# A change to a kernel

A Trainium2 kernel in Tile. Each change is traced through the code before it is run; then its result is given, and at the end why.

## The inputs

From the reference program:

~~~python
kernel_name = 'mk_adaln_ffn_d1_seqx_r4_e95f4a'
_drawn_inputs = setup_inputs
def setup_inputs(seed: int=0):
    np.random.seed(seed)
    _w = jnp.asarray
    def _rec_inputs():
        import jax
        import jax.numpy as jnp
        _rk = jax.random.key(seed)
        x = -7.109e-05 + 0.9999 * jax.random.normal(jax.random.fold_in(_rk, 1), (64, 64, 1024), jnp.float32)
        _lenS = 64 - jax.random.randint(jax.random.fold_in(_rk, 7), (64,), 0, max(1, 64 // 4) + 1, jnp.int32)
        _lenS2 = 64 - jax.random.randint(jax.random.fold_in(_rk, 8), (64,), 0, max(1, 64 // 4) + 1, jnp.int32)
        itok_B_0_15 = jax.random.randint(jax.random.fold_in(_rk, 11), (64,), 0, 16, jnp.int32)
        return (x, itok_B_0_15)
    x, itok_B_0_15 = _rec_inputs()
    def _L0_cond_setup():
        import jax, jax.numpy as jnp
        import numpy as np
        B, C, T = (64, 64, 1024)
        S, D = (16, 64)
        key = jax.random.key(seed)
        k1, k2, k3 = jax.random.split(key, 3)
        x = jax.random.normal(k1, (B, C, T), dtype=jnp.float32)
        condition = jax.random.randint(k2, (B,), 0, S, dtype=jnp.int64)
        bound = float(np.sqrt(6.0 / C))
        weights = jax.random.uniform(k3, (S, C, D), dtype=jnp.float32, minval=-bound, maxval=bound)
        return {'x': x, 'condition': condition, 'weights': weights}
    _L0_cond_all = _L0_cond_setup()
    _L0_cond_in = {k: v for k, v in _L0_cond_all.items() if k in ('weights',)}
    del _L0_cond_all
    def _L0_ffn_setup():
        import jax, jax.numpy as jnp
        import numpy as np
        BATCH, SEQ, D = (2, 512, 1024)
        K, TOPK, RANK = (64, 16, 16)
        ALPHA = 32.0
        SCALING = ALPHA / RANK
        key = jax.random.key(seed)
        k1, k2, k3, k4 = jax.random.split(key, 4)
        x = jax.random.normal(k1, (BATCH, SEQ, D), dtype=jnp.float32)
        A = jax.random.normal(k2, (K, RANK, D), dtype=jnp.float32) * 0.02
        B = jax.random.normal(k3, (K, D, RANK), dtype=jnp.float32) * 0.02
        Wr = jax.random.normal(k4, (K, D), dtype=jnp.float32) * 0.02
        return {'x': x, 'A': A, 'B': B, 'Wr': Wr}
    _L0_ffn_all = _L0_ffn_setup()
    _L0_ffn_in = {k: v for k, v in _L0_ffn_all.items() if k in ('A', 'B', 'Wr')}
    del _L0_ffn_all
    return {'x': x, 'itok_B_0_15': itok_B_0_15, 'L0_cond_weights': _L0_cond_in['weights'], 'L0_ffn_A': _L0_ffn_in['A'], 'L0_ffn_B': _L0_ffn_in['B'], 'L0_ffn_Wr': _L0_ffn_in['Wr']}
def setup_inputs(seed=0):
    import zlib
    import numpy as np
    out = dict(_drawn_inputs(seed))
    spreads = {}
    factors = {}
    for name, (base, spread) in spreads.items():
        noise = np.random.default_rng([zlib.crc32(name.encode()), seed]).standard_normal(out[name].shape)
        drawn = base * np.exp(spread * noise) if base else spread * noise
        out[name] = jnp.asarray(drawn.astype(out[name].dtype))
    for name, factor in factors.items():
        out[name] = (out[name] * factor).astype(out[name].dtype)
    return out
~~~

## The kernel

This version passes the check below. Lines that stand in the diff are not repeated here, as marked.

~~~python
from contextlib import ExitStack
import concourse.bass as bass
import concourse.tile as tile
from concourse import mybir
from concourse.bass import ds, ts
from concourse.masks import make_identity
from concourse._compat import with_exitstack
F32 = mybir.dt.float32
I32 = mybir.dt.int32
AF = mybir.ActivationFunctionType
ALU = mybir.AluOpType
PSUM = bass.MemoryType.PSUM
P = 128
BANK = 512
TOPK = 16
SCALING = 2.0
TAKEN = -3.0e38
TPG = 4
# ... lines 19 to 25 stand in the diff
    tc: tile.TileContext,
    x: bass.AP,
    x_t: bass.AP,
    cond: bass.AP,
    cw: bass.AP,
    a_t: bass.AP,
    b_t: bass.AP,
    wr_t: bass.AP,
    out: bass.AP,
):
    nc = tc.nc
# ... lines 37 to 43 stand in the diff
    HT = T // 2
    assert 2 * C == P and C == D and KR == T and HT == BANK == CH * P and TOPK == 16
    assert 2 * K == P and NT % TPG == 0
    const = ctx.enter_context(tc.tile_pool(name="const", bufs=1))
    blocks = ctx.enter_context(tc.tile_pool(name="blocks", bufs=1))
# ... lines 49 to 62 stand in the diff
    def sub(o, a, b):
        nc.vector.tensor_tensor(o, a, b, ALU.subtract)
    xq = {}
    def load_x(g: int, i: int, j: int, queue=nc.sync):
# ... lines 67 to 73 stand in the diff
        return t
    cond_b = const.tile([P, B], I32)
    load_x(0, 0, 0, nc.scalar)
    a11 = load_block("a11", a_t, 0, 0, apool, 2)
    nc.scalar.dma_start(cond_b, cond.to_broadcast([P, B]))
    load_x(0, 1, 0)
    a21 = load_block("a21", a_t, 1, 0, apool)
# ... lines 81 to 87 stand in the diff
    b22 = load_block("b22", b_t, 1, 1, bpool)
    b11 = load_block("b11", b_t, 0, 0, bpool)
    b21 = load_block("b21", b_t, 1, 0, bpool)
    row_i = const.tile([P, 1], I32)
    nc.gpsimd.iota(row_i, [[0, 1]], base=0, channel_multiplier=1)
    row = const.tile([P, 1], F32)
    nc.vector.tensor_copy(row[:C], row_i[:C])
    nc.vector.tensor_scalar(row[C:], row_i[C:], float(C), None, ALU.subtract)
    idx = const.tile([P, NT], I32)
    for j in range(2):
        h = slice(j * C, (j + 1) * C)
        nc.vector.tensor_scalar(
            idx[h],
            cond_b[h].rearrange("p (n j) -> p n j", j=2)[:, :, j],
            float(C),
            row[h],
            ALU.mult,
            ALU.add,
# ... lines 106 to 115 stand in the diff
        w_st = small.tile([P, TPG, D], F32, tag="w_st", name=f"w_st_{g}")
        for i in range(TPG):
            n = g * TPG + i
            nc.gpsimd.indirect_dma_start(
                out=w_st[:, i, :],
                out_offset=None,
                in_=cw,
                in_offset=bass.IndirectOffsetOnAxis(ap=idx[:, n : n + 1], axis=0),
            )
        ws[g] = w_st
    gather(0)
    hb = {
        (i, j): blocks.tile([P, CH, HN], F32, name=f"hb{i}{j}") for i in range(2) for j in range(2)
    }
# ... lines 130 to 136 stand in the diff
                nc.tensor.matmul(
                    s[e, h, :],
                    lhsT=wr_sb[:, c, :],
                    rhs=xq[g, c // CH, h][:, c % CH, :],
                    start=(h == 0 and c < 2),
# ... lines 142 to 169 stand in the diff
    def route_top(st):
        g, scs = st["g"], st["sc"]
        top = small.tile([P, TPG, 16], F32, tag="tops", name=f"tops_{g}", bufs=1)
        neg = small.tile([P, TPG], F32, tag="negs", name=f"negs_{g}", bufs=1)
        e = small.tile([P, TPG, K], F32, tag="es", name=f"es_{g}", bufs=1)
        total = small.tile([P, TPG], F32, tag="totals", name=f"totals_{g}", bufs=1)
        inv = small.tile([P, TPG], F32, tag="invs", name=f"invs_{g}", bufs=1)
        for i in range(TPG):
            nc.vector.max(top[:, i, 0:8], scs[:, i, :])
        nc.vector.tensor_scalar(neg, top[:, :, 0], -1.0, None, ALU.mult)
        st.update(top=top, neg=neg, e=e, total=total, inv=inv)
    def exps(st, *tiles):
        for i in tiles:
            nc.scalar.activation(
                st["e"][:, i, :],
                st["sc"][:, i, :],
                AF.Exp,
                bias=st["neg"][:, i : i + 1],
                scale=1.0,
            )
    def rest(st, *tiles):
        g, top, e, total, inv = (st[k] for k in ("g", "top", "e", "total", "inv"))
        for i in tiles:
            left = small.tile([P, K], F32, tag="left", name=f"left_{g}_{i}", bufs=1)
            left2 = small.tile([P, K], F32, tag="left2", name=f"left2_{g}_{i}", bufs=1)
            nc.vector.match_replace(
                out=left,
                in_to_replace=top[:, i, 0:8],
                in_values=st["sc"][:, i, :],
                imm_value=TAKEN,
            )
            nc.vector.max(top[:, i, 8:16], left)
            nc.vector.match_replace(
                out=left2, in_to_replace=top[:, i, 8:16], in_values=left, imm_value=TAKEN
            )
            nc.vector.scalar_tensor_tensor(
                e[:, i, :],
                left2,
                TAKEN,
                e[:, i, :],
                ALU.is_le,
                ALU.mult,
                accum_out=total[:, i : i + 1],
            )
            if i + 1 == TPG:
                nc.vector.reciprocal(inv, total)
                nc.vector.tensor_scalar(inv, inv, SCALING, None, ALU.mult)
    def scaled(st):
        st["g2"] = []
        for i in range(TPG):
            g2 = small.tile([P, 2, K], F32, tag=f"g2_{i}", name=f"g2_{st['g']}_{i}", bufs=1)
            nc.scalar.activation(
                g2,
                st["e"][:, i, :].unsqueeze(1).to_broadcast([P, 2, K]),
                AF.Copy,
                scale=st["inv"][:, i : i + 1],
# ... lines 226 to 235 stand in the diff
        for c in range(CH):
            for s in range(2):
                for b in range(2):
                    r = slice(b * C, (b + 1) * C)
# ... lines 240 to 246 stand in the diff
                        )
        def tokens(t):
            return t.rearrange("p c (s b d) -> p c s b d", s=2, b=2)
        g_ij = tokens(gg[:, ts(i, HN)].unsqueeze(1).to_broadcast([P, CH, HN]))
        for b in range(2):
            nc.vector.tensor_tensor(
                tokens(hb[j, i])[:, :, :, b, :], zp[b], g_ij[:, :, :, b, :], ALU.mult
            )
    def left_sums(l):
        l11, l12, l21, l22 = l[0, 0], l[1, 0], l[0, 1], l[1, 1]
        ops = {"p1": l11, "p2": l12, "p4": l22}
        def tile_of(p):
            ops[p] = extra.tile([P, CH, HN], F32, tag="ex", name=f"sum_{p}")
            return ops[p]
        def s3():
            sub(l21, l11, l21)
            ops["p7"] = l21
        def s2():
            sub(tile_of("p6"), l22, ops["p7"])
        def s1():
            add(tile_of("p5"), ops["p6"], l11)
        def s4():
            sub(tile_of("p3"), l12, ops["p6"])
        def s1_s2():
            add(tile_of("p5"), l21, l22)
            sub(tile_of("p6"), ops["p5"], l11)
        return ops, {"s1": s1, "s2": s2, "s3": s3, "s4": s4, "s1_s2": s1_s2}
    LEAVES = ("p1", "p2", "p3", "p6", "p4", "p7", "p5")
    STAY = ("p1", "p2", "p3", "p5")
    RAW = ("p1", "p2", "p3")
    ORDER = {
        "h": ("p1", "p2", "p4", "p6", "p7", "p5", "p3"),
        "o": ("p1", "p7", "p4", "p6", "p5", "p2", "p3"),
    }
    FIRST = {
# ... lines 282 to 287 stand in the diff
    for k in "ho":
# ... lines 289 to 307 stand in the diff
        if k == "o":
            steps = [
                step(sub, "p5", q12, q11),
                step(sub, "p6", q22, "p5"),
                step(sub, "p4", q21, "p6"),
                step(sub, "p7", q22, q12),
            ]
            return steps if j in RAW else [raw] + steps
        stay.update({(k, j, "p1"): q11, (k, j, "p2"): q21, (k, j, "p3"): q22, (k, j, "p5"): q12})
        return [
            step(sub, "p7", q22, q12),
            lambda: sub(q12, q12, q11),
            step(sub, "p6", q22, q12),
            step(sub, "p4", q21, "p6"),
        ]
    parents, to_fetch, ring, stay = [], [], [], {}
    def order_of_use():
        for n in range(len(parents) + 1):
            for p in LEAVES:
                m = n - 1 if p in ("p3", "p4") else n
                if 0 <= m < len(parents):
                    par = parents[m]
                    if par["level"] == 2 and (par["kind"] == "o" or p not in STAY):
                        to_fetch.append((par["kind"], par["j"], p))
# ... lines 332 to 338 stand in the diff
        if (k, j, p) in stay:
            return stay[k, j, p]
# ... lines 341 to 366 stand in the diff
            )
        def both():
            for s in range(2):
                par["bank"][s] = acc.tile([P, BANK], F32, tag="acc", name=f"{kind}_{g}_{j}_{s}")
            for c in range(CH):
# ... lines 372 to 382 stand in the diff
            sub(t2, t1, l11)
            sub(t3, l11, l21)
            sub(t4, l12, t2)
            par["leaf"] = dict(p1=l11, p2=l12, p3=t4, p4=l22, p5=t1, p6=t2, p7=t3)
        def mm(bank, p, first):
            w, v = weights(kind, j, p), par["leaf"][p]
            for c in range(2):
# ... lines 390 to 396 stand in the diff
                )
            if (kind, j, p) not in stay:
                fetch()
        par.update(begin=begin, half=half, both=both, prepare=prepare, mm=mm)
        return par
    def run(par, before, after, hooks):
        two = par and par["level"] == 2
# ... lines 404 to 414 stand in the diff
        def third():
            before["mm"](before["bank"]["x"], "p3", False)
            nc.scalar.copy(before["q"][0][1], before["bank"]["x"])
        def fourth():
            before["mm"](before["bank"]["w"], "p4", False)
            part(before, 1, 0, "w", "a")
        if par:
            par["begin"]()
        if two:
            par["mm"](bank("x"), "p1", True)
            copied("r1")
            par["mm"](bank("y"), "p2", True)
            part(par, 0, 0, "y", "r1")
        elif par and hooks["both"]:
            par["both"]()
        elif par:
            par["half"](0)
        if tail:
            third()
        if two:
            par["mm"](par["bank"]["x"], "p6", False)
            copied("a")
        if tail:
            fourth()
        for f in hooks["mid"]:
            f()
        if after and after["level"] == 2:
            after["prepare"]()
        for f in hooks["late"]:
            f()
        if two:
            par["mm"](bank("w"), "p7", True)
            par["mm"](par["bank"]["x"], "p5", False)
            copied("b")
            part(par, 1, 1, "w", "b")
# ... lines 450 to 456 stand in the diff
        o, q = st["os"][0, 1], par["q"]
        for s, k, v in ((0, 0, q[0][0]), (1, 1, q[1][1]), (0, 1, par["val"]["b"]), (1, 0, par["val"]["a"])):
            add(o[:, s, ts(k, HALF)], o[:, s, ts(k, HALF)], v)
        z = acc.tile([P, HALF], F32, tag="acc", name="last_z")
        for s, k, p, b, queue in ((0, 1, "p3", z, nc.sync), (1, 0, "p4", par["bank"]["w"], nc.scalar)):
            par["mm"](b, p, p == "p3")
            add(o[:, s, ts(k, HALF)], b, o[:, s, ts(k, HALF)])
# ... lines 464 to 503 stand in the diff
                x[ds((g * TPG + 2 * i) * P, 2 * P), ts(j, BANK)].rearrange("(s p) t -> p s t", p=P),
            )
    def o_parents(st, order, levels, whole):
        g = st["g"]
        m_ = {}
        def into(i, j, t, last=False):
            o = st["os"][i, j]
            add(o, o, t)
            if last:
                nc.sync.dma_start(
                    out[ds((g * TPG + 2 * i) * P, 2 * P), ts(j, BANK)].rearrange(
                        "(s p) t -> p s t", p=P
                    ),
# ... lines 517 to 526 stand in the diff
                elif j == "p2":
                    into(0, 0, m, True)
                    late()
                elif j == "p6":
                    add(m_["p1"], m_["p1"], m)
# ... lines 532 to 537 stand in the diff
                elif j == "p5":
                    assert {"p6", "p7"} <= m_.keys()
                    add(m, m, m_["p1"])
                    into(1, 1, m, True)
                    late()
                else:
                    into(0, 1, m, True)
            return f
        return [
# ... lines 547 to 568 stand in the diff
    def at(n, when, f, *args):
        hooks[n][when].append(lambda: f(*args))
    def x_operands(st):
        l = {(i, j): xq[st["g"], i, j] for i in range(2) for j in range(2)}
        st["x_ops"], st["x_sums"] = left_sums(l)
    def h_operands(st):
        st["h_ops"], st["h_sums"] = left_sums(hb)
    def sums(st, which, *steps):
        for s in steps:
            st[which][s]()
    def a_sums(which):
        t1, t2, t3, t4 = a12, at2, at3, at4
        if which == 1:
            sub(t1, a12, a11)
        elif which == 2:
            sub(t2, a22, t1)
        elif which == 3:
            sub(t3, t2, a11)
        else:
            sub(t4, a21, t2)
    def b_sums(which):
        if which == 1:
            sub(b12, b12, b11)
        elif which == 2:
            sub(bt2, b22, b12)
        elif which == 3:
            sub(bt3, bt2, b11)
        else:
            sub(b21, b21, bt2)
    def steps_of(lst, n):
        for _ in range(n):
            if lst:
                lst.pop(0)()
    b_steps = [
# ... lines 603 to 614 stand in the diff
            fetch()
    st, nxt = sts[0], sts[1]
    h, o = st["h"], st["o"]
    x_operands(st)
    a_sums(1)
    sums(st, "x_sums", "s1_s2")
    a_sums(2)
    at(h + 1, "mid", a_sums, 3)
    at(h + 1, "end", scores_t, st)
    at(h + 1, "end", sums, st, "x_sums", "s3")
    at(h + 2, "mid", turn, st)
    at(h + 2, "mid", a_sums, 4)
    at(h + 2, "end", scores, st)
    at(h + 3, "mid", route_top, st)
    at(h + 3, "mid", sums, st, "x_sums", "s4")
    at(h + 3, "end", exps, st, 0, 1, 2, 3)
    at(h + 4, "mid", rest, st, 0, 1, 2, 3)
    at(h + 4, "end", scaled, st)
    at(h + 4, "end", b_sums, 1)
    at(h + 5, "mid", gates, st)
    at(h + 5, "mid", gated, st, 0, 0)
    at(h + 5, "end", b_sums, 2)
    at(h + 6, "mid", b_sums, 3)
    at(h + 6, "end", h_operands, st)
    at(o, "mid", gated, st, 1, 0)
    at(o, "mid", sums, st, "h_sums", "s3")
    at(o, "end", gated, st, 1, 1)
    at(o, "end", sums, st, "h_sums", "s2")
    at(o + 1, "mid", gated, st, 0, 1)
    at(o + 2, "mid", sums, st, "h_sums", "s1")
    at(o + 3, "mid", sums, st, "h_sums", "s4")
    at(o + 4, "mid", b_sums, 4)
    for k, n in ((h + 4, 2), (h + 5, 5), (h + 6, 1), (o + 1, 4), (o + 3, 4), (o + 5, 4)):
        at(k, "end", steps_of, a_steps, n)
    for k, n in ((h + 6, 4), (o, 1), (o + 1, 3), (o + 2, 6), (o + 3, 3), (o + 4, 5), (o + 5, 2)):
# ... lines 650 to 696 stand in the diff
        after = parents[n + 1] if n + 1 < len(parents) else None
        run(par, parents[n - 1] if n else None, after, hooks[n])
    finish(parents[-1], sts[-1])
_OUT = (64, 64, 1024)
def kernel(x, itok_B_0_15, L0_cond_weights, L0_ffn_A, L0_ffn_B, L0_ffn_Wr):
    import numpy as np
    import concourse.bacc as bacc
    from concourse.bass_utils import run_bass_kernel_spmd
# ... lines 705 to 718 stand in the diff
    nc = bacc.Bacc("TRN2", target_bir_lowering=False, num_devices=1)
    arrays, args = {}, []
    for name, a in laid.items():
        a = np.ascontiguousarray(a)
        arrays[f"in_{name}_dram"] = a
        args.append(
            nc.dram_tensor(
                f"in_{name}_dram", a.shape, mybir.dt.from_np(a.dtype), kind="ExternalInput"
            ).ap()
        )
    out = nc.dram_tensor("out_dram", (B * C, T), F32, kind="ExternalOutput").ap()
    with tile.TileContext(nc) as tc:
        kernel_body(tc, *args, out)
    r = run_bass_kernel_spmd(nc, [arrays], core_ids=[0])
    return r.results[0]["out_dram"].reshape(_OUT)
~~~

## The check

Each version is built for the chip and then run in the instruction-level simulator with its race detector on. The run must end, and the outputs must be finite and agree with the reference within bounds. A version can fail by a data race, a semaphore race, a deadlock, NaN or inf, wrong values, a read of memory that it has not written, or a refusal by the build. The simulator fills memory that was never written with NaN and refuses most reads of bytes that still belong to an earlier tile. Tile gives a tile its slot at its first write; tiles of one tag take their slots in the order in which the code first writes them, while other ready work may be reordered; a deadlock over slots is found when the kernel is built.

## Change 1, to the kernel above

~~~diff
--- before.py
+++ after.py
@@ -19,7 +19,8 @@
 CH = 4
 HN = TPG * P // 2
 HALF = BANK // 2
-RING = 14
+RING = 13
+KC = 16
 @with_exitstack
 def kernel_body(
     ctx: ExitStack,
@@ -37,7 +38,7 @@
     N, T = x.shape
     B = cond.shape[1]
     C, D = N // B, cw.shape[1]
-    KR = a_t.shape[1] * a_t.shape[4]
+    KR = b_t.shape[0] * b_t.shape[3] * b_t.shape[2]
     K = wr_t.shape[1]
     NT = N // P
     NG = NT // TPG
@@ -49,14 +50,13 @@
     extra = ctx.enter_context(tc.tile_pool(name="extra", bufs=3))
     xp = ctx.enter_context(tc.tile_pool(name="xp", bufs=1))
     small = ctx.enter_context(tc.tile_pool(name="small", bufs=2))
-    mp = ctx.enter_context(tc.tile_pool(name="mp", bufs=5))
-    rp = ctx.enter_context(tc.tile_pool(name="rp", bufs=4))
-    acc = ctx.enter_context(tc.tile_pool(name="acc", bufs=7, space=PSUM))
-    ps_s = ctx.enter_context(tc.tile_pool(name="ps_s", bufs=1, space=PSUM))
+    rp = ctx.enter_context(tc.tile_pool(name="rp", bufs=3))
+    acc = ctx.enter_context(tc.tile_pool(name="acc", bufs=8, space=PSUM))
     ctx.enter_context(tc.manual_schedule())
     apool = ctx.enter_context(tc.tile_pool(name="apool", bufs=1, side="right"))
     first_group = ctx.enter_context(ExitStack())
     bpool = first_group.enter_context(tc.tile_pool(name="bpool", bufs=1, side="right"))
+    mp0 = first_group.enter_context(tc.tile_pool(name="mp0", bufs=5, side="right"))
     bsum = first_group.enter_context(tc.tile_pool(name="bsum", bufs=4, side="right"))
     def add(o, a, b):
         nc.vector.tensor_tensor(o, a, b, ALU.add)
@@ -67,7 +67,7 @@
         t = xq[g, i, j] = xp.tile([P, CH, HN], F32, tag=f"x{i}{j}", name=f"x_{g}_{i}{j}")
         queue.dma_start(t, x_t[g, i, j])
     def load_block(name, src, r, c, pool, parts=1):
-        t = pool.tile([P, CH, BANK], F32, name=name)
+        t = pool.tile(src.shape[2:], F32, name=name)
         for k in range(parts):
             s = ts(k, CH // parts)
             nc.sync.dma_start(t[:, s, :], src[r, c][:, s, :])
@@ -81,7 +81,7 @@
     load_x(0, 0, 1)
     load_x(0, 1, 1)
     a12 = load_block("a12", a_t, 0, 1, apool)
-    wr_sb = const.tile([P, 2 * CH, K], F32)
+    wr_sb = bpool.tile([P, 2 * CH, K], F32, name="wr_sb")
     nc.sync.dma_start(wr_sb, wr_t.rearrange("(c p) k -> p c k", p=P))
     a22 = load_block("a22", a_t, 1, 1, apool)
     b12 = load_block("b12", b_t, 0, 1, bpool)
@@ -106,10 +106,10 @@
         )
     ident = const.tile([P, P], F32)
     make_identity(nc, ident)
-    idle = ps_s.tile([P, P], F32, tag="s", name="idle")
+    idle = acc.tile([P, P], F32, tag="acc", name="idle")
     for _ in range(10):
         nc.tensor.matmul(idle, lhsT=ident, rhs=ident, start=True, stop=True)
-    two_i = const.tile([P, K], F32)
+    two_i = bpool.tile([P, K], F32, name="two_i")
     nc.vector.tensor_tensor(two_i, ident[:, 0:K], ident[:, K:P], ALU.add)
     ws = {}
     def gather(g: int):
@@ -130,7 +130,7 @@
     gg = blocks.tile([P, TPG * P], F32, name="gg")
     def scores_t(st):
         g = st["g"]
-        s = ps_s.tile([P, 2, HN], F32, tag="s", name=f"st_{g}")
+        s = acc.tile([P, 2, HN], F32, tag="acc", name=f"st_{g}")
         for h in range(2):
             for c in range(2 * CH):
                 e = slice((c % 2) * K, (c % 2 + 1) * K)
@@ -142,28 +142,42 @@
                     stop=(c >= 2 * CH - 2),
                     skip_group_check=True,
                 )
-        st_sb = small.tile([P, 2 * HN], F32, tag="st_sb", name=f"st_sb_{g}", bufs=1)
+        st_sb = bpool.tile([P, 2 * HN], F32, tag="st_sb", name=f"st_sb_{g}")
         nc.scalar.copy(st_sb, s.rearrange("p h n -> p (h n)"))
         st["st"] = st_sb
     def turn(st):
         g = st["g"]
-        sp = ps_s.tile([P, TPG, K], F32, tag="s", name=f"sp_{g}")
+        sp = acc.tile([P, TPG, K], F32, tag="acc", name=f"sp_{g}")
         for i in range(TPG):
             nc.tensor.matmul(
                 sp[:, i, :], lhsT=st["st"][:, ts(i, P)], rhs=two_i, start=True, stop=True
             )
-        zr = small.tile([P, TPG, K], F32, tag="zr", name=f"zr_{g}", bufs=1)
+        zr = bpool.tile([P, TPG, K], F32, tag="zr", name=f"zr_{g}")
         nc.scalar.copy(zr, sp)
         st["zr"] = zr
     def scores(st):
         g = st["g"]
-        sw = ps_s.tile([P, TPG, K], F32, tag="s", name=f"sw_{g}")
+        sw = acc.tile([P, TPG, K], F32, tag="acc", name=f"sw_{g}")
         for i in range(TPG):
             for j in range(2):
                 r = slice(j * C, (j + 1) * C)
-                nc.tensor.matmul(
-                    sw[r, i, :], lhsT=ws[g][r, i, :], rhs=st["zr"][r, i, :], start=True, stop=True
-                )
+                if "zr" in st:
+                    nc.tensor.matmul(
+                        sw[r, i, :],
+                        lhsT=ws[g][r, i, :],
+                        rhs=st["zr"][r, i, :],
+                        start=True,
+                        stop=True,
+                    )
+                    continue
+                for k in range(2):
+                    nc.tensor.matmul(
+                        sw[r, i, ts(k, K // 2)].rearrange("p (d k) -> p d k", d=2),
+                        lhsT=ws[g][r, i, :],
+                        rhs=halves(st["z"][i // 2, k])[r, i % 2, :, HALF:],
+                        start=True,
+                        stop=True,
+                    )
         scs = small.tile([P, TPG, K], F32, tag="sc", name=f"sc_{g}", bufs=1)
         nc.scalar.copy(scs, sw)
         st["sc"] = scs
@@ -226,10 +240,12 @@
             )
             st["g2"].append(g2)
     def gates(st):
-        gp = ps_s.tile([P, TPG, P], F32, tag="s", name=f"gp_{st['g']}")
+        gp = acc.tile([P, TPG, P], F32, tag="acc", name=f"gp_{st['g']}")
         for i in range(TPG):
             nc.tensor.transpose(gp[:, i, :], st["g2"][i].rearrange("p a k -> p (a k)"), ident)
         nc.scalar.copy(gg.rearrange("p (i n) -> p i n", n=P), gp)
+    def halves(m):
+        return m.rearrange("p s (d k) -> p s d k", d=2)
     def gated(st, i, j):
         g, z = st["g"], st["z"].pop((i, j))
         zp = [acc.tile([P, CH, 2, D], F32, tag="acc", name=f"zp_{g}_{i}{j}_{b}") for b in range(2)]
@@ -240,7 +256,7 @@
                     for e in range(2):
                         nc.tensor.matmul(
                             zp[b][e * D : (e + 1) * D, c, s, :],
-                            lhsT=z[r, s, ds(c * P + e * D, D)],
+                            lhsT=halves(z)[r, s, c // 2, ds(c % 2 * P + e * D, D)],
                             rhs=ws[g][r, 2 * i + s, :],
                             start=True,
                             stop=True,
@@ -282,6 +298,7 @@
         "h": ("p1", "p2", "p5", "p6", "p7", "p4", "p3"),
         "o": ("p1", "p7", "p6", "p2", "p5", "p4", "p3"),
     }
+    WIDTH = {"h": HALF + KC, "o": HALF}
     def quads(t, w):
         return [[t[:, 2 * i : 2 * i + 2, ts(j, w)] for j in range(2)] for i in range(2)]
     leaf_d = {}
@@ -289,19 +306,22 @@
         for j in ORDER[k]:
             for p in LEAVES:
                 if k == "o" or p not in STAY:
-                    leaf_d[k, j, p] = tc.dram_tile([P, 2, HALF], F32, name=f"{k}_{j}_{p}")
+                    leaf_d[k, j, p] = tc.dram_tile([P, 2, WIDTH[k]], F32, name=f"{k}_{j}_{p}")
     for j, (r, c) in {"p1": (0, 0), "p2": (1, 0), "p3": (1, 1)}.items():
         (q11, _), (q21, q22) = quads(b_t[r, c], HALF)
         leaf_d.update({("o", j, "p1"): q11, ("o", j, "p2"): q21, ("o", j, "p3"): q22})
     def leaf_steps(k, j, block, pool):
-        (q11, q12), (q21, q22) = quads(block, HALF)
+        (q11, q12), (q21, q22) = quads(block, WIDTH[k])
         made = {}
+        def staged(name):
+            t = pool.tile([P, 2 * (HALF + KC)], F32, tag="leaf", name=name)
+            return t[:, : 2 * WIDTH[k]].rearrange("p (c k) -> p c k", c=2)
         def raw():
             for t, p in ((q11, "p1"), (q21, "p2"), (q22, "p3")):
                 nc.sync.dma_start(leaf_d[k, j, p], t)
         def step(op_, p, a, b):
             def f():
-                made[p] = pool.tile([P, 2, HALF], F32, tag="leaf", name=f"{k}s_{j}_{p}")
+                made[p] = staged(f"{k}s_{j}_{p}")
                 op_(made[p], *(made[v] if isinstance(v, str) else v for v in (a, b)))
                 nc.sync.dma_start(leaf_d[k, j, p], made[p])
             return f
@@ -332,7 +352,8 @@
     def fetch():
         if to_fetch:
             key = to_fetch.pop(0)
-            t = pools["bp"].tile([P, 2, HALF], F32, tag="b", name="l{}_{}_{}".format(*key))
+            t = pools["bp"].tile([P, 2 * (HALF + KC)], F32, tag="b", name="l{}_{}_{}".format(*key))
+            t = t[:, : 2 * WIDTH[key[0]]].rearrange("p (c k) -> p c k", c=2)
             nc.sync.dma_start(t, leaf_d[key])
             ring.append((key, t))
     def weights(k, j, p):
@@ -341,26 +362,36 @@
         key, t = ring.pop(0)
         assert key == (k, j, p)
         return t
-    pools = {}
+    pools = {"mp": mp0}
     def parent(kind, st, j, level, left, whole, done):
         g = st["g"]
         par = {"kind": kind, "g": g, "j": j, "level": level, "done": done}
+        width = WIDTH[kind] if g > 1 else HALF
         def begin():
-            m = mp.tile([P, 2, BANK], F32, tag="m", name=f"m_{g}_{kind}_{j}")
-            q = [[m[:, i, ts(k, HALF)] for k in range(2)] for i in range(2)]
-            par.update(m=m, q=q, bank={}, val={})
+            name = f"m_{g}_{kind}_{j}"
+            if g and kind == "h":
+                m = pools["zp"].tile([P, 2, 2 * (HALF + KC)], F32, tag="z", name=name)
+            else:
+                m = pools["mp"].tile([P, 2, BANK], F32, tag="m", name=name)
+            v = halves(m)[:, :, :, :width]
+            par.update(m=m, v=v, q=[[v[:, i, k, :] for k in range(2)] for i in range(2)])
+            par.update(bank={}, val={}, width=width)
+        def whole_w(c):
+            w = whole[j][:, c, :]
+            return w.rearrange("p (d k) -> p d k", d=2)[:, :, :HALF] if kind == "h" else w
         def half(s):
-            b = par["bank"][s] = acc.tile(
-                [P, BANK], F32, tag="acc", name=f"{kind}_{g}_{j}_{s}"
-            )
+            par["bank"][s] = acc.tile([P, BANK], F32, tag="acc", name=f"{kind}_{g}_{j}_{s}")
             for c in range(CH):
                 piece(s, c)
-            nc.scalar.copy(par["m"][:, s, :], b)
+            copy_out(s)
+        def copy_out(s):
+            b = par["bank"][s].rearrange("p (d k) -> p d k", d=2)
+            nc.scalar.copy(par["v"][:, s, :, :], b)
         def piece(s, c):
             nc.tensor.matmul(
                 par["bank"][s],
                 lhsT=left()[j][:, c, ts(s, P)],
-                rhs=whole[j][:, c, :],
+                rhs=whole_w(c),
                 start=c == 0,
                 stop=c == CH - 1,
                 skip_group_check=True,
@@ -372,11 +403,12 @@
                 for s in range(2):
                     piece(s, c)
             for s in range(2):
-                nc.scalar.copy(par["m"][:, s, :], par["bank"][s])
+                copy_out(s)
         def prepare():
             lp = pools["lp"]
             t1, t2, t3, t4 = (
-                lp.tile([P, 2, P], F32, tag=n, name=f"l_{n}") for n in ("t1", "t2", "t3", "t4")
+                lp.tile([P, 2, P], F32, tag=n, name=f"l_{n}", bufs=1 if n == "t2" else 2)
+                for n in ("t1", "t2", "t3", "t4")
             )
             (l11, l21), (l12, l22) = quads(left()[j], P)
             add(t1, l21, l22)
@@ -390,7 +422,7 @@
                 nc.tensor.matmul(
                     bank,
                     lhsT=v[:, c, :],
-                    rhs=w[:, c, :],
+                    rhs=w[:, c, :width],
                     start=first and c == 0,
                     stop=c == 1,
                     skip_group_check=True,
@@ -404,11 +436,17 @@
         tail = before and before["level"] == 2
         def bank(n):
             par["bank"][n] = acc.tile(
-                [P, HALF], F32, tag="acc", name=f"{par['kind']}_{par['g']}_{par['j']}_{n}"
+                [P, par["width"]],
+                F32,
+                tag="acc",
+                name=f"{par['kind']}_{par['g']}_{par['j']}_{n}",
             )
             return par["bank"][n]
         def copied(n):
-            par["val"][n] = pools["lt"].tile([P, HALF], F32, tag=n, name=f"l_{n}")
+            lt = pools["lt"].tile(
+                [P, HALF + KC], F32, tag=n, name=f"l_{n}", bufs=2 if n == "a" else 1
+            )
+            par["val"][n] = lt[:, : par["width"]]
             nc.scalar.copy(par["val"][n], par["bank"]["x"])
         def part(pr, i, j, n, v):
             add(pr["q"][i][j], pr["bank"][n], pr["val"][v])
@@ -450,7 +488,7 @@
         elif par and not hooks["both"]:
             par["half"](1)
         if before:
-            before["done"](before["m"])
+            before["done"](before["m"], before["v"])
         for f in hooks["end"]:
             f()
     def finish(par, st):
@@ -464,40 +502,42 @@
             queue.dma_start(out[ts(st["g"] * TPG + s, P), ts(1, BANK)], o[:, s, :])
     def z_parents(st, order, levels, whole):
         st["z"] = {}
-        held, m_ = set(), {}
+        held, m_, v_ = set(), {}, {}
+        def acc_to(a, b):
+            add(v_[a], v_[a], v_[b])
         def done(j):
-            def f(m):
-                m_[j] = m
+            def f(m, v):
+                m_[j], v_[j] = m, v
                 held.add(j)
                 if j == "p2":
-                    add(m, m, m_["p1"])
+                    acc_to("p2", "p1")
                     st["z"][0, 0] = m
                 elif j == "p6":
-                    add(m_["p1"], m_["p1"], m)
+                    acc_to("p1", "p6")
                 elif j == "p3":
-                    add(m_["p1"], m_["p1"], m)
+                    acc_to("p1", "p3")
                     st["z"][0, 1] = m_["p1"]
                 if j == "p7":
                     assert "p6" in held
-                    add(m, m, m_["p1"])
+                    acc_to("p7", "p1")
                 if {"p7", "p4"} <= held and (1, 0) not in held:
                     held.add((1, 0))
-                    add(m_["p4"], m_["p4"], m_["p7"])
+                    acc_to("p4", "p7")
                     st["z"][1, 0] = m_["p4"]
                 if {"p7", "p4", "p5"} <= held and (1, 1) not in held:
                     held.add((1, 1))
-                    add(m_["p7"], m_["p7"], m_["p5"])
+                    acc_to("p7", "p5")
                     st["z"][1, 1] = m_["p7"]
-                    add(m_["p1"], m_["p1"], m_["p5"])
+                    acc_to("p1", "p5")
             return f
         return [
             parent("h", st, j, n, lambda: st["x_ops"], whole, done(j))
             for j, n in zip(order, levels)
         ]
-    def load_res(st):
+    def load_res(st, *quarters):
         g = st["g"]
-        st["os"] = {}
-        for i, j in ((0, 0), (1, 0), (1, 1), (0, 1)):
+        st.setdefault("os", {})
+        for i, j in quarters:
             o = st["os"][i, j] = rp.tile([P, 2, BANK], F32, tag="o", name=f"o_{g}_{i}{j}")
             nc.sync.dma_start(
                 o,
@@ -517,10 +557,10 @@
                     o,
                 )
         def late():
-            if {"p2", "p5"} <= m_.keys():
+            if {"p2", "p5", "p4"} <= m_.keys():
                 into(0, 1, m_["p5"])
         def done(j):
-            def f(m):
+            def f(m, v):
                 m_[j] = m
                 if j == "p1":
                     into(0, 0, m)
@@ -532,6 +572,7 @@
                     into(1, 0, m_["p1"], {"p7", "p4"} <= m_.keys())
                 elif j == "p4":
                     into(1, 0, m, {"p7", "p6"} <= m_.keys())
+                    late()
                 elif j == "p7":
                     into(1, 1, m)
                     into(1, 0, m, {"p4", "p6"} <= m_.keys())
@@ -547,22 +588,27 @@
             parent("o", st, j, n, lambda: st["h_ops"], whole, done(j))
             for j, n in zip(order, levels)
         ]
-    at2 = apool.tile([P, CH, BANK], F32, name="at2")
-    at3 = apool.tile([P, CH, BANK], F32, name="at3")
-    at4 = apool.tile([P, CH, BANK], F32, name="at4")
+    at2 = apool.tile([P, CH, 2 * (HALF + KC)], F32, name="at2")
+    at3 = apool.tile([P, CH, 2 * (HALF + KC)], F32, name="at3")
+    at4 = apool.tile([P, CH, 2 * (HALF + KC)], F32, name="at4")
     ar = {"p1": a11, "p2": a21, "p3": a22, "p4": at4, "p5": a12, "p6": at2, "p7": at3}
     bt2 = bpool.tile([P, CH, BANK], F32, name="bt2")
     bt3 = bpool.tile([P, CH, BANK], F32, name="bt3")
     br = {"p1": b11, "p2": b21, "p3": b22, "p4": b21, "p5": b12, "p6": bt2, "p7": bt3}
     sts = [{"g": g} for g in range(NG)]
-    for st in sts:
-        order = ORDER if st["g"] else FIRST
-        st["h"] = len(parents)
-        lv = {0: (1,) * 7, 1: (1, 1, 2, 2, 2, 2, 2)}.get(st["g"], (2,) * 7)
-        parents += z_parents(st, order["h"], lv, ar)
-        st["o"] = len(parents)
-        lv = (2,) * 7 if st["g"] else (1,) * 7
-        parents += o_parents(st, order["o"], lv, br)
+    for k, g in (
+        [("h", 0), ("o", 0), ("h", 1)]
+        + [(k, n) for g in range(2, NG) for k, n in (("h", g), ("o", g - 1))]
+        + [("o", NG - 1)]
+    ):
+        st = sts[g]
+        order = (ORDER if g else FIRST)[k]
+        st[k] = len(parents)
+        if k == "h":
+            lv = {0: (1,) * 7, 1: (1, 1, 2, 2, 2, 2, 2)}.get(g, (2,) * 7)
+            parents += z_parents(st, order, lv, ar)
+        else:
+            parents += o_parents(st, order, (2,) * 7 if g else (1,) * 7, br)
     order_of_use()
     hooks = [{"mid": [], "late": [], "end": [], "both": False} for _ in parents + [None]]
     hooks[0]["both"] = True
@@ -603,12 +649,12 @@
         f for j in ("p2", "p1", "p3", "p5", "p6", "p7", "p4") for f in leaf_steps("o", j, br[j], bsum)
     ]
     a_steps = [f for j in ("p5", "p6", "p7", "p4", "p3") for f in leaf_steps("h", j, ar[j], bsum)]
+    late_steps = []
     def a_leaf(j):
-        for f in leaf_steps("h", j, ar[j], pools["al"]):
-            f()
+        late_steps.extend(leaf_steps("h", j, ar[j], pools["al"]))
     def second_level():
         first_group.close()
-        for n, b in (("bp", RING), ("lp", 2), ("lt", 2), ("al", 6)):
+        for n, b in (("bp", RING), ("lp", 2), ("lt", 2), ("zp", 6), ("mp", 3), ("al", 2)):
             pools[n] = ctx.enter_context(tc.tile_pool(name=n, bufs=b, reuse_waits="tile"))
     def fetches(n):
         for _ in range(n):
@@ -650,47 +696,76 @@
         at(k, "end", steps_of, b_steps, n)
     at(o + 6, "mid", steps_of, b_steps, 5)
     at(o + 6, "end", steps_of, b_steps, 99)
+    at(h + 1, "mid", gather, 1)
+    for i, j in ((0, 0), (1, 0), (0, 1), (1, 1)):
+        at(o, "end", load_x, 1, i, j)
+    at(o + 2, "mid", x_operands, nxt)
+    at(o + 2, "mid", scores_t, nxt)
+    at(o + 3, "mid", turn, nxt)
+    at(o + 3, "end", sums, nxt, "x_sums", "s3")
+    at(o + 4, "mid", scores, nxt)
+    at(o + 4, "end", route_top, nxt)
+    at(o + 5, "mid", exps, nxt, 0, 1)
+    at(o + 5, "end", exps, nxt, 2, 3)
+    at(o + 6, "late", rest, nxt, 0)
+    st = nxt
+    h, o = st["h"], st["o"]
+    at(h + 0, "mid", fetches, 5)
+    at(h + 0, "end", fetches, 5)
+    at(h + 1, "mid", fetches, RING - 10)
+    for n in range(3):
+        at(h + n, "late", rest, st, n + 1)
+    at(h + 3, "mid", scaled, st)
+    at(h + 3, "end", gates, st)
+    at(h + 6, "mid", gated, st, 0, 0)
+    at(h + 6, "mid", gated, st, 1, 0)
+    at(h + 8, "mid", gated, st, 1, 1)
+    at(h + 8, "mid", gated, st, 0, 1)
+    at(h + 2, "end", a_leaf, "p1")
+    at(h + 3, "mid", a_leaf, "p2")
+    for n in range(8):
+        at(h + 3 + n // 2, ("late", "end")[n % 2], steps_of, late_steps, 1)
+    for st in sts[2:]:
+        n = st["h"] + 7
+        last = st["g"] + 1 == NG
+        at(n + 1, "mid", scores, st)
+        at(n + 1, "late", route_top, st)
+        at(n + 2, "mid", exps, st, 0, 1)
+        at(n + 2, "end", exps, st, 2, 3)
+        for i in range(TPG):
+            at(n + (3 + i // 2 if last else 4 + i), ("late", "end")[last and i % 2], rest, st, i)
+        at(n + (5 if last else 8), "mid", scaled, st)
+        at(n + (5 if last else 8), "late", gates, st)
+        m = n + (5 if last else 8)
+        at(m, "end", gated, st, 0, 0)
+        at(m, "end", gated, st, 1, 0)
+        m = n + (7 if last else 9)
+        at(m, "mid", gated, st, 1, 1)
+        at(m, "mid", gated, st, 0, 1)
     for st in sts:
         g, h, o = st["g"], st["h"], st["o"]
-        nxt = sts[g + 1] if g + 1 < NG else None
-        if g:
-            at(h + 0, "late", rest, st, 1)
-            at(h + 1, "late", rest, st, 2)
-            at(h + 2, "late", rest, st, 3)
-            at(h + 0, "end", sums, st, "x_sums", "s2")
+        if not g:
+            at(h + 2, "mid", load_res, st, (0, 0), (1, 0), (1, 1))
+        else:
+            if g > 1:
+                at(h - 1, "mid", x_operands, st)
+                at(h + 1, "mid" if g == 2 else "late", sums, st, "x_sums", "s3")
+            at(h + 1, "end", sums, st, "x_sums", "s2")
             at(h + 2, "end", sums, st, "x_sums", "s1")
             at(h + 3, "end", sums, st, "x_sums", "s4")
-            at(h + 2, "end", scaled, st)
-            at(h + 3, "mid", gates, st)
-            at(h + 4, "mid", gated, st, 0, 0)
-            at(h + 6, "mid", h_operands, st)
-            at(h + 6, "mid", gated, st, 1, 0)
-            at(h + 6, "end", sums, st, "h_sums", "s3")
-            at(o + 0, "mid", gated, st, 1, 1)
+            at(o - 2, "end", h_operands, st)
+            at(o - 1, "end", sums, st, "h_sums", "s3")
             at(o + 0, "end", sums, st, "h_sums", "s2")
-            at(o + 1, "mid", gated, st, 0, 1)
             at(o + 1, "end", sums, st, "h_sums", "s1")
             at(o + 2, "end", sums, st, "h_sums", "s4")
-        at(h + (4 if g == 1 else 2), "mid", load_res, st)
-        if g == 1:
-            at(h + 0, "mid", fetches, 5)
-            at(h + 0, "end", fetches, 5)
-            at(h + 1, "mid", fetches, RING - 10)
-            at(h + 2, "end", a_leaf, "p1")
-            at(h + 3, "end", a_leaf, "p2")
-        if nxt:
-            at(h + 1, "mid", gather, g + 1)
-            for i, j in ((0, 0), (1, 0), (0, 1), (1, 1)):
-                at(o, "end", load_x, g + 1, i, j)
-            at(o + 2, "mid", x_operands, nxt)
-            at(o + 2, "mid", scores_t, nxt)
-            at(o + 3, "mid", turn, nxt)
-            at(o + 3, "end", sums, nxt, "x_sums", "s3")
-            at(o + 4, "mid", scores, nxt)
-            at(o + 4, "end", route_top, nxt)
-            at(o + 5, "mid", exps, nxt, 0, 1)
-            at(o + 5, "end", exps, nxt, 2, 3)
-            at(o + 6, "late", rest, nxt, 0)
+            at(o - 4, "mid", load_res, st, (0, 0), (1, 0), (1, 1))
+            if g + 1 < NG:
+                at(h + 3, "mid", gather, g + 1)
+                at(h + 3, "end", load_x, g + 1, 0, 0)
+                at(h + 4, "end", load_x, g + 1, 1, 0)
+                at(h + 5, "mid", load_x, g + 1, 1, 1)
+                at(h + 6, "mid", load_x, g + 1, 0, 1)
+        at(o + 5, "mid", load_res, st, (0, 1))
     for n, par in enumerate(parents):
         if n == sts[1]["h"]:
             second_level()
@@ -705,14 +780,17 @@
     B, C, T = x.shape
     K, R, _ = L0_ffn_A.shape
     rows = np.asarray(x).reshape(B * C, T)
-    def in_blocks(t):
-        return t.reshape(2, CH, P, 2, BANK).transpose(0, 3, 2, 1, 4)
+    def in_blocks(*ts_):
+        parts = [t.reshape(2, CH, P, 2, 2, -1).transpose(0, 3, 2, 1, 4, 5) for t in ts_]
+        return np.concatenate(parts, -1).reshape(2, 2, P, CH, -1)
     laid = {
         "x": rows,
         "x_t": rows.reshape(-1, 2, HN, 2, CH, P).transpose(0, 3, 1, 5, 4, 2),
         "cond": np.asarray(itok_B_0_15).reshape(1, B),
         "cw": np.asarray(L0_cond_weights).reshape(-1, L0_cond_weights.shape[2]),
-        "a_t": in_blocks(np.asarray(L0_ffn_A).transpose(2, 1, 0).reshape(T, R * K)),
+        "a_t": in_blocks(
+            np.asarray(L0_ffn_A).transpose(2, 1, 0).reshape(T, R * K), np.asarray(L0_ffn_Wr).T
+        ),
         "b_t": in_blocks(np.asarray(L0_ffn_B).transpose(2, 0, 1).reshape(R * K, T)),
         "wr_t": np.asarray(L0_ffn_Wr).T,
     }
~~~

### Trace

1. The diff, hunk by hunk.
 - Constants: RING 14→13, KC=16. KR is now read from `b_t`.
 - Pools: `rp` 4→3, `acc` 7→8 with `ps_s` gone, `mp` replaced by `mp0` and a later `mp` of 3.
 - `load_block` takes the source shape. `wr_sb`, `two_i`, `st_sb` and `zr` move to `bpool`.
 - `scores` gains a branch that reads `st["z"]`. `halves` is added and `gated` indexes through it.
 - Leaves of kind h are 272 wide. `parent` takes `m` from `zp` or `mp` and adds views `v`.
 - `lp` and `lt` get per-tag bufs. `z_parents` adds through `v_`.
 - `load_res` takes quarters. `late` also needs p4.
 - The parent list is interleaved, the hooks are rewritten, and `a_t` carries Wr columns.

2. Shapes. `in_blocks` reshapes A's 1024 columns to 2×2×256 and Wr's 64 to 2×2×16, then concatenates: 272 per half, 544 per block row. That equals `2 * (HALF + KC)`, the width of `at2`. `b_t` stays at 512. KR = 2·4·128 = 1024 = T, so the assert holds. An h leaf matmul writes 272 fp32 = 1088 bytes, inside a 2 KiB bank.

3. The extra score columns. `scores` reads `halves(...)[r, i % 2, :, HALF:]`, which is 2×16 columns for each k, so two k give 64 = K. They are written by `part`, `copied` and `scalar.copy` through views of `width`, 272 for g > 1. For g = 1 `width` is HALF, and `scores` takes the `zr` branch there, so columns 256..271 are not read. `halves` in group 0 splits 512 into 2×256, and `ds(c % 2 * P + e * D, D)` ends at 256. Closed.

4. Space, in bytes.
 - Left side: const about 960, blocks 18432, extra 12288, xp 16384, small about 7008, rp 12288; sum 67360.
 - apool 7×8704 = 60928, running sum 128288.
 - First group: six b blocks 49152, wr 2048, two_i 256, st_sb 2048, zr 1024, mp0 20480, bsum 8704; sum 83712. Total 212000.
 - The Trainium skill's SBUF page gives about 208 KiB usable, 212992, so it fits by about 1 KB.
 - Second phase: bp 28288, lp 7168, lt 4352, zp 26112, mp 12288, al 4352 = 82560, less than 83712. Fits.

5. PSUM. `acc` has 8 bufs of one bank each and `ps_s` is gone: 8 banks, which is what the skill's PSUM page gives per partition. No overflow.

6. The new parent order. N = 4096, so NT = 32 and NG = 8. The list gives h0=0, o0=7, h1=14, h2=21, o1=28, h3=35, o2=42, ..., h7=91, o6=98, o7=105. Every middle o group is followed by an h group. The last two, o6 and o7, are adjacent.

7. `late` and quarter (0,1). `run(n)` calls `before["done"]`, so parent k finishes in run k+1, just before the end hooks. In FIRST, o is p1,p7,p6,p2,p5,p4,p3: p4 at o+5 finishes in run o+6 and `late` fires once there. In ORDER, o is p1,p7,p4,p6,p5,p2,p3: p2 finishes in run o+6 and `late` fires once. `load_res(st, (0, 1))` at o+5 mid comes before both. The write precedes the add.

8. `rp` slots, first and middle trips. Does quarter (0,1) find a slot among three?
 - Group 0: (0,0) gets its last add and store in run o+4, so (0,1) at o+5 can have that slot.
 - Group 1, o=28: (0,0), (1,0), (1,1) load at 24, after group 0 finished in run 14. (1,0) is finished by p6 in run o+4 = 32. At 33 mid one slot is free, and (0,1) can take it from the free pool.
 - Group 2 loads at 38; group 1's last store is in run 35. Closed for groups up to 6, since successive o groups stand 14 apart.

9. `rp` slots, last trip. Are slots free when group 7 loads? Its hook is `at(o - 4, "mid", load_res, st, (0, 0), (1, 0), (1, 1))` with o = 105, hence run 101. Group 6 has o = 98 and loaded its three quarters at 94, filling all three slots. Its releases:
 - (1,0): last add in run 102.
 - (1,1): p5, run 103.
 - (0,0): p2, run 104.
 So at 101 mid no slot is free, and three loads ask for slots.

10. Could the loads merely wait? Each is `nc.sync.dma_start(o, ...)`, and the stores that free group 6's slots are `nc.sync.dma_start(out[...], o)` in `into`, written in runs 102–104, behind the loads on the same issuing queue. In code order the sync queue stands at a load whose wait needs a store behind it. The skill's DMA page says semaphore waits happen on the issuing sequencer before dispatch, so the store is never issued.

11. Could reordering of ready work rescue it? If the stores moved ahead, group 7's three tiles would take the three slots as (1,0), (1,1) and (0,0) of group 6 drained. Tiles of one tag are first written in code order, so group 6's (0,1), loaded in run 103, comes after them. It then needs a group 7 quarter to be released, the earliest being (1,0) in run 109.
 Group 6's `into(0, 1, m_["p5"])` in run 104 and the p3 add in run 105 need that (0,1) tile. They stand on VectorE ahead of all group 7 `into` adds. They also hold group 6's `m` tiles for p5 and p3, out of only three `mp` slots shared with o7. The o7 parents p1, p7, p4 and p6 must be live to finish (1,0), p7 being kept until p5 and p1 too, so they cannot fit in what is left. The cycle stays closed.

12. Remaining places, briefly. `second_level` runs at n = 14 after `first_group.close()`, with `reuse_waits="tile"` on the new pools. The h2 `x_operands` at h−1 = 20 mid follows the group 2 loads at 17–20; its (0,1) load at h1+6 = 20 mid is registered by group 1's loop turn before group 2's hooks, so the dictionary holds it.

13. Weighing. Shapes, space and the extra columns close. The `rp` request of run 101 exceeds three slots on every schedule, and the release it needs lies behind it. Forecast: the build finds a slot deadlock at the last two output groups.

Verdict before the run: it deadlocks (chance of passing: 7 in 100).

### Result

The version deadlocked.

~~~text
DeadlockException: Deadlock detected!
Tile o_7_00_6614 (needed by I-6615, InstDMACopy from kernel.py::542) is waiting for a slot of tag 'o' of pool 'rp' (bufs=3); all of that tag's slots are held by o_6_00_6235, o_6_10_6237, o_6_11_6239.
If the tiles on a line above must be live at the same time, raise bufs= for their tag or give some of them another tag.
  line 808, in kernel: with tile.TileContext(nc) as tc:
~~~

## Trying a fix

Step 9 found this: `o_7_00` is the load of run 101, while `o_6_00`, `o_6_10` and `o_6_11` fill `rp` (bufs=3). The last group's quarters must be loaded only after group 6's stores stand ahead of them. Other groups can keep their early loads.

~~~diff
--- before.py
+++ after.py
@@ -759,6 +759,6 @@
             at(o + 1, "end", sums, st, "h_sums", "s1")
             at(o + 2, "end", sums, st, "h_sums", "s4")
-            at(o - 4, "mid", load_res, st, (0, 0), (1, 0), (1, 1))
             if g + 1 < NG:
+                at(o - 4, "mid", load_res, st, (0, 0), (1, 0), (1, 1))
                 at(h + 3, "mid", gather, g + 1)
                 at(h + 3, "end", load_x, g + 1, 0, 0)
@@ -766,4 +766,7 @@
                 at(h + 5, "mid", load_x, g + 1, 1, 1)
                 at(h + 6, "mid", load_x, g + 1, 0, 1)
+            else:
+                at(o - 1, "end", load_res, st, (0, 0), (1, 1))
+                at(o, "end", load_res, st, (1, 0))
         at(o + 5, "mid", load_res, st, (0, 1))
     for n, par in enumerate(parents):
~~~

By the end hooks of run 104 only group 6's (0,1) holds a slot, so two loads fit; its store in run 105 precedes the third. The first adds come in runs 106 and 107, and (0,1) at run 110 takes the slot freed in 109. The `m` tiles peak at three live, which fits `mp`. Space is unchanged. The main risk is a fault that the deadlock hid, such as the early close of `mp0`; it looks moderate. Chance of passing: 76 in 100.

The patched version produced NaN or inf.

~~~text
NonfiniteError: h_p1_p6_165 has 69632 nan elements, 100%
~~~

### A second try, on top of the first

The run shows that the deadlock is gone and that a fault it hid now appears. All 69632 = 128·2·272 elements of `h_p1_p6` are NaN: the leaf is read before it is stored. Group 1's level-2 parents 16 to 20 queue 14 fetches before it (2, then 3 a run). `fetches` brings 13, so the second use, p7 in run 16, fetches `h_p1_p6`. Its step is the third of `late_steps`, in run 18 late. The change put h2 right behind h1 and spread these steps. By the same count `h_p2_p6` is fetched in run 17 at p7 but stored in run 20. Both leaf sets must be stored by then; starting them once runs 14 and 15 have finished with `a11` and `a21` keeps the ring full.

~~~diff
--- before.py
+++ after.py
@@ -722,8 +722,8 @@
     at(h + 8, "mid", gated, st, 1, 1)
     at(h + 8, "mid", gated, st, 0, 1)
-    at(h + 2, "end", a_leaf, "p1")
-    at(h + 3, "mid", a_leaf, "p2")
-    for n in range(8):
-        at(h + 3 + n // 2, ("late", "end")[n % 2], steps_of, late_steps, 1)
+    at(h, "end", a_leaf, "p1")
+    at(h + 1, "end", a_leaf, "p2")
+    for n in range(4):
+        at(h + 1 + n // 2, ("late", "end")[n % 2], steps_of, late_steps, 2)
     for st in sts[2:]:
         n = st["h"] + 7
~~~

The p1 steps now end in run 15 and the p2 steps in run 16, so every store precedes its fetch: `h_p1_p6` in run 16 and `h_p2_p6` in run 17 after the late hooks. The in-place subtractions follow the last whole use of `a11` and `a21`. Each staged tile is stored before its `al` slot is needed again, so two slots suffice, and space is unchanged. What remains is a further hidden fault in the new order, or a value error. Chance of passing: 80 in 100.

The patched version passed the check.

The run confirms both patches for the check: it built, no NaN remained, and the values agreed. The patched version was not run on a chip. They cure both faults, and 13 ring slots and three `o` slots stay. Given up are the last group's loads in run 101, now in runs 104 and 105, and the spacing of `late_steps`. One quarter could load at the end of run 103, when (1,1)'s slot is free. The second try's "Both leaf sets must be stored by then" asks for too much: by its own count `h_p1_p4` and `h_p2_p7` are fetched only in run 18 and `h_p2_p4` in run 19, so those three could be stored later.

## Why change 1 failed

The rule for the first fault comes from the message: a tile waits for a free slot of its tag. Before the change, a group's quarters were loaded at h + 2 (h + 4 for group 1), after the previous o group had finished, with four slots.

The second fault has its own rule: a DRAM leaf must be stored before the `fetch` that reads it in code order. That fetch runs a ring's depth of uses ahead, so the store's deadline is the fetch and not the parent that uses the leaf. Waits keep the code's order and do not turn a read placed before its store into a later one. Before the change, the whole o phase of group 1 stood between its h parents and those of group 2, so its leaves came first in `to_fetch`. `a_leaf` also ran all its steps at once, in runs 16 and 17.

On a chip. The build stops while the instructions are being ordered, so no program exists and nothing reaches a chip.

The trace in hindsight. Step 9 decided the deadlock, with step 6's recount of the parent order. Its runs 101, 102, 103 and 104 check against `ORDER` and the one-trip delay of `done`, and the message's holders match.

Step 11 is false in one clause: "p7 being kept until p5 and p1 too". In `done`, p7's `m` is read only by its own two `into` calls; of the two, only p1's is kept, until p5. The conclusion "they cannot fit in what is left" stands without that clause: group 6's p5 and p3 hold two of the three `mp` slots and p1's tile takes the third, so p7's has none. Its other cycle, with o_6_01 behind group 7's tiles, holds in code order but was not run, since the build stopped at o_7_00.

Step 4's totals, 212000 and 82560 bytes, recount correctly. The trace missed the NaN: step 12 looks at the start of the second phase without setting the runs of `late_steps` against the fetches, though step 6 had already placed h2 at 21, directly behind h1. The same count also catches `h_p1_p7`: the p4 use in run 17 fetched it before its store in that run's late hooks. The patched version stores it in run 15.

To carry over. When a change reorders work groups or cuts a tag's slots, tabulate per group the run of each first write and each last use, and do the last groups separately: there the spacing may shrink so that a load is placed before the releases it needs. Where a ring prefetches, also set each leaf's store against the run of its fetch, for the first groups too.
